# A change to a kernel

A Trainium2 kernel in Tile for eight cores. Each change is traced through the code before it is run; then its result is given, and at the end why.

## The inputs

From the reference program:

~~~python
kernel_name = 'mk_adaln_d1_jaxref_r4_4b7ff3'
_drawn_inputs = setup_float32
def setup_float32(seed: int=0):
    np.random.seed(seed)
    _w = jnp.asarray
    def _L0_attn_setup():
        import jax, jax.numpy as jnp
        import numpy as np
        B, S, D = (4, 512, 256)
        key = jax.random.key(0)
        kx, kq, kk, kv = jax.random.split(key, 4)
        bound = float(np.sqrt(6.0 / (D + D)))
        return {'x': jax.random.normal(kx, (B, S, D), dtype=jnp.float32), 'WQ': jax.random.uniform(kq, (D, D), jnp.float32, -bound, bound), 'WK': jax.random.uniform(kk, (D, D), jnp.float32, -bound, bound), 'WV': jax.random.uniform(kv, (D, D), jnp.float32, -bound, bound)}
    _L0_attn_in = _L0_attn_setup()
    def _L0_ffn_setup():
        import jax, jax.numpy as jnp
        import numpy as np
        D_MODEL = 256
        M = 64
        INNER = 16
        key = jax.random.key(0)
        ks = jax.random.split(key, 9)
        def init(k, shape, fan_in):
            bound = 1.0 / np.sqrt(fan_in)
            return jax.random.uniform(k, shape, jnp.float32, -bound, bound)
        x = jax.random.normal(ks[0], (16, 1024, D_MODEL), dtype=jnp.float32)
        Win = init(ks[1], (D_MODEL, M), D_MODEL)
        bin_ = init(ks[2], (M,), D_MODEL)
        W1 = init(ks[3], (M, INNER), 1)
        b1 = init(ks[4], (M, INNER), 1)
        W2 = init(ks[5], (M, INNER), INNER)
        b2 = init(ks[6], (M,), INNER)
        Wout = init(ks[7], (M, D_MODEL), M)
        bout = init(ks[8], (D_MODEL,), M)
        return {'x': x, 'Win': Win, 'bin_': bin_, 'W1': W1, 'b1': b1, 'W2': W2, 'b2': b2, 'Wout': Wout, 'bout': bout}
    _L0_ffn_in = _L0_ffn_setup()
    _L0_c = _w((lambda *s: np.random.randn(*s).astype(np.float32) * 0.05)(8, 256))
    _L0_wmod = _w((lambda *s: np.random.randn(*s).astype(np.float32) * 0.05)(256, 6 * 256) * 256 ** (-0.5))
    _d = {'L0_attn_x': _L0_attn_in['x'], 'L0_attn_WQ': _L0_attn_in['WQ'], 'L0_attn_WK': _L0_attn_in['WK'], 'L0_attn_WV': _L0_attn_in['WV'], 'L0_ffn_Win': _L0_ffn_in['Win'], 'L0_ffn_bin_': _L0_ffn_in['bin_'], 'L0_ffn_W1': _L0_ffn_in['W1'], 'L0_ffn_b1': _L0_ffn_in['b1'], 'L0_ffn_W2': _L0_ffn_in['W2'], 'L0_ffn_b2': _L0_ffn_in['b2'], 'L0_ffn_Wout': _L0_ffn_in['Wout'], 'L0_ffn_bout': _L0_ffn_in['bout'], 'L0_c': _L0_c, 'L0_wmod': _L0_wmod}
    _x0 = _d['L0_attn_x']
    _d['L0_attn_x'] = jax.random.normal(jax.random.fold_in(jax.random.key(0), 1), (8, 512, 256), dtype=_x0.dtype)
    del _x0
    return _d
def setup_float32(seed=0):
    import zlib
    import numpy as np
    out = dict(_drawn_inputs(seed))
    spreads = {}
    factors = {'L0_ffn_Win': 3.397, 'L0_ffn_bin_': 8.0, 'L0_ffn_W1': 3.351, 'L0_ffn_bout': 3.224}
    for name, (base, spread) in spreads.items():
        noise = np.random.default_rng([zlib.crc32(name.encode()), seed]).standard_normal(out[name].shape)
        drawn = base * np.exp(spread * noise) if base else spread * noise
        out[name] = jnp.asarray(drawn.astype(out[name].dtype))
    for name, factor in factors.items():
        out[name] = (out[name] * factor).astype(out[name].dtype)
    return out
def setup_inputs():
    return {k: jnp.asarray(v).astype(jnp.bfloat16) for k, v in setup_float32(0).items()}
~~~

## The kernel

This version passes the check below.

~~~python
from contextlib import ExitStack
import concourse.bass as bass
from concourse import mybir
from concourse.libnrt import PhysicalAddress, logical_to_physical_core_id, get_dma_mask_from_physical
F32 = mybir.dt.float32
BF = mybir.dt.bfloat16
ALU = mybir.AluOpType
ACT = mybir.ActivationFunctionType
AX = mybir.AxisListType
SHARD = ("core_a", "core_b", "hbm")
ACT_SET = "natural_log_exp_and_others"
def input_shard_spec():
    return {"L0_attn_x": (SHARD, None, None), "L0_c": (SHARD, None)}
def kernel(tc, ins, outs):
    nc = tc.nc
    out = outs[0]
    P = 128
    NT = 4
    S, D, M = 512, 256, 64
    NEG = -1.0e30
    PIECES = [slice(0, 2), slice(2, 3), slice(3, 4)]
    NDVE = 5
    NWARM = 26
    PE, DVE, AC, PL, SP = nc.tensor, nc.vector, nc.scalar, nc.gpsimd, nc.sync
    with ExitStack() as es:
        sb = es.enter_context(tc.tile_pool(name="sb", bufs=1))
        wk = es.enter_context(tc.tile_pool(name="wk", bufs=4))
        ps = es.enter_context(tc.tile_pool(name="ps", bufs=8, space=bass.MemoryType.PSUM))
        def bank(shape, dt, name):
            return ps.tile(shape, dt, name=name, tag="mm")
        def st(shape, dt, name):
            return sb.tile(shape, dt, name=name)
        every = st([P, 8, NT, D], BF, "every")
        mine = every[:, 0]
        cc = es.enter_context(tc.collective(replica_groups=[list(range(8))], shared_outs=[every[:]],
                                            sems=len(PIECES)))
        ms = ExitStack()
        ms.enter_context(tc.manual_schedule())
        x = st([P, NT, D], BF, "x")
        cT = st([P, 2], BF, "cT")
        wmod = st([P, 2, 6 * D], BF, "wmod")
        wq = st([P, 2, D], BF, "wq")
        wkk = st([P, 2, D], BF, "wkk")
        wv = st([P, 2, D], BF, "wv")
        win = st([P, 2, M], BF, "win")
        w1 = st([P, 8], BF, "w1")
        b1 = st([P, 8], BF, "b1")
        w2 = st([P, 8], BF, "w2")
        bin_ = st([P, 1], BF, "bin_")
        b2 = st([M, 1], BF, "b2")
        wout = st([M + 1, D], BF, "wout")
        xin = ins["L0_attn_x"][0].rearrange("(i p) d -> p i d", p=P)
        wmin = ins["L0_wmod"][:, :].rearrange("(p k) n -> p k n", k=2)
        def kpn(name):
            return ins[name][:, :].rearrange("(k p) n -> p k n", p=P)
        AC.dma_start(out=cT[:], in_=ins["L0_c"][0].rearrange("(p k) -> p k", k=2))
        SP.dma_start(out=x[:, 0:2, :], in_=xin[:, 0:2, :])
        AC.dma_start(out=wq[:], in_=kpn("L0_attn_WQ"))
        SP.dma_start(out=wkk[:], in_=kpn("L0_attn_WK"))
        AC.preload_act_table_set(ACT_SET)
        SP.dma_start(out=wmod[:, :, 0:512], in_=wmin[:, :, 0:512])
        SP.dma_start(out=x[:, 2:4, :], in_=xin[:, 2:4, :])
        SP.dma_start(out=wmod[:, :, 512:768], in_=wmin[:, :, 512:768])
        SP.dma_start(out=wv[:], in_=kpn("L0_attn_WV"))
        SP.dma_start(out=wmod[:, :, 768:1536], in_=wmin[:, :, 768:1536])
        SP.dma_start(out=win[:], in_=kpn("L0_ffn_Win"))
        for t, name in ((w1, "L0_ffn_W1"), (b1, "L0_ffn_b1"), (w2, "L0_ffn_W2")):
            for j in range(2):
                SP.dma_start(out=t[j * M:(j + 1) * M, :], in_=ins[name][:, j * 8:(j + 1) * 8])
        ident = st([P, P], BF, "ident")
        mask = st([P, P], BF, "mask")
        ones = st([P, P], BF, "ones")
        eps = st([P, 1], F32, "eps")
        DVE.memset(ones[:], 1.0)
        DVE.memset(mask[:], 0.0)
        DVE.memset(eps[:], 1e-5)
        PL.affine_select(out=ident[:], in_=ones[:], pattern=[[-1, P]], compare_op=ALU.is_equal,
                         fill=0.0, base=0, channel_multiplier=1)
        PL.affine_select(out=mask[:], in_=mask[:], pattern=[[-1, P]], compare_op=ALU.is_ge,
                         fill=NEG, base=0, channel_multiplier=1)
        for j in range(2):
            PL.dma_start(out=bin_[j * M:(j + 1) * M, :], in_=ins["L0_ffn_bin_"][:].unsqueeze(1))
        PL.dma_start(out=b2[:], in_=ins["L0_ffn_b2"][:].unsqueeze(1))
        PL.dma_start(out=wout[0:M, :], in_=ins["L0_ffn_Wout"][:, :])
        PL.dma_start(out=wout[M:M + 1, :], in_=ins["L0_ffn_bout"][:].unsqueeze(0))
        pw = bank([P, S], F32, "pw")
        for z in range(NWARM):
            PE.matmul(pw[:, 0:P], lhsT=ones[:], rhs=ones[:], start=True, stop=True)
        ec = st([P, 2], F32, "ec")
        sc = st([P, 2], F32, "sc")
        sch = st([P, 2], BF, "sch")
        scl = st([P, 2], BF, "scl")
        n1 = st([P, NT, D], BF, "n1")
        hT = st([P, 2, S], BF, "hT")
        qT = st([P, 2, S], BF, "qT")
        v = st([P, NT, D + 1], BF, "v")
        x2 = st([P, NT, D], BF, "x2")
        n2 = st([P, NT, D], BF, "n2")
        h2T = st([P, 2, S], BF, "h2T")
        sT = st([P, S], BF, "sT")
        gT = st([M + 1, S], BF, "gT")
        mcol = st([P, 6], F32, "mcol")
        m2col = st([P, 6], F32, "m2col")
        A = st([P, 2, D], BF, "A")
        w1f = st([P, 8], F32, "w1f")
        b1f = st([P, 8], F32, "b1f")
        nb1 = st([P, 8], F32, "nb1")
        w2f = st([P, 8], F32, "w2f")
        binf = st([P, 1], F32, "binf")
        wind = st([P, 2, P], BF, "wind")
        windc = st([P, 2, P], BF, "windc")
        id2 = st([P, M], BF, "id2")
        id2f = st([P, M], F32, "id2f")
        w2d = st([P, 8, M], BF, "w2d")
        sbb = st([P, 2], BF, "sbb")
        cst = st([P, 1], F32, "cst")
        w2b1 = st([P, 8], F32, "w2b1")
        gbias = st([M, 1], F32, "gbias")
        gbr = st([M + 1, D], BF, "gbr")
        woutg = st([M + 1, D], BF, "woutg")
        wvg = st([P, 2, D], BF, "wvg")
        sx1 = st([P, 2, 6], F32, "sx1")
        mv1 = st([P, 2, 2], F32, "mv1")
        def gate_diag(src, name):
            sg = st([P, 2], F32, "sg" + name)
            mg = st([P, 2], F32, "mg" + name)
            dgt = st([P, 2, P], BF, "dgt" + name)
            PL.tensor_scalar(sg[:], src, 0.0, 0.5, ALU.is_ge, ALU.subtract)
            PL.tensor_tensor(mg[:], src, sg[:], ALU.mult)
            PL.tensor_scalar(mg[:], mg[:], 4.0, 0.5, ALU.mult, ALU.max)
            PL.tensor_tensor(mg[:], mg[:], sg[:], ALU.mult)
            PL.tensor_tensor(dgt[:], ident[:].unsqueeze(1).broadcast_to([P, 2, P]),
                             mg[:].unsqueeze(2).broadcast_to([P, 2, P]), ALU.mult)
            return dgt
        def gate_rows(dgt, name):
            pg = bank([P, D], F32, "pg" + name)
            PE.matmul(pg[:], lhsT=ones[:], rhs=dgt[:].rearrange("p k n -> p (k n)"), start=True, stop=True)
            return pg
        def mod_cols(dst, base, n):
            for j in range(n):
                m = 0
                for k in range(2):
                    for s in (sch, scl):
                        PE.matmul(dst[:, j:j + 1], lhsT=wmod[:, k, base + j * P: base + (j + 1) * P],
                                  rhs=s[:, k:k + 1], start=(m == 0), stop=(m == 3))
                        m += 1
        def stats(srcs):
            n = len(srcs)
            sx = wk.tile([P, n, 6], F32, name="sx", tag="sx")
            mv = wk.tile([P, n, 2], F32, name="mv", tag="mv")
            for i in range(n):
                DVE.bn_stats(sx[:, i, :], srcs[i])
            for i in range(n):
                DVE.bn_aggr(mv[:, i, :], sx[:, i, :])
            return mv
        def rstd(mv, n):
            rs = wk.tile([P, n], F32, name="rs", tag="rs")
            AC.activation(rs[:], mv[:, :, 1], ACT.Ln, bias=eps[:, 0:1])
            AC.activation(rs[:], rs[:], ACT.Exp, scale=-0.5)
            return rs
        def norm1(h, mv, rs):
            for a in range(2):
                i = 2 * h + a
                DVE.tensor_scalar(n1[:, i, :], x[:, i, :], mv[:, a, 0:1], rs[:, a:a + 1], ALU.subtract, ALU.mult)
        def trans1(h):
            pt = bank([P, 2, 2, P], BF, "pth")
            for k in range(2):
                for a in range(2):
                    PE.transpose(pt[:, k, a, :], n1[:, 2 * h + a, k * P:(k + 1) * P], ident[:])
            return pt
        def evac_h(h, pt):
            cs = slice(2 * h * P, (2 * h + 2) * P)
            src = pt[:].rearrange("p k a t -> p k (a t)")
            DVE.tensor_scalar(hT[:, 0, cs], src[:, 0], mcol[:, 2:3], mcol[:, 0:1], ALU.mult, ALU.add)
            AC.activation(hT[:, 1, cs], src[:, 1], ACT.Identity, scale=mcol[:, 3:4], bias=mcol[:, 1:2])
        def qproj(h):
            cs = slice(2 * h * P, (2 * h + 2) * P)
            pq = bank([P, 2, 2 * P], F32, "pq")
            for m in range(2):
                for k in range(2):
                    PE.matmul(pq[:, m, :], lhsT=A[:, k, m * P:(m + 1) * P], rhs=hT[:, k, cs],
                              start=(k == 0), stop=(k == 1))
            AC.copy(qT[:, 0, cs], pq[:, 0, :])
            DVE.tensor_copy(qT[:, 1, cs], pq[:, 1, :])
        def vproj(h):
            pv = bank([P, 2, D], F32, "pv")
            for a in range(2):
                i = 2 * h + a
                for k in range(2):
                    PE.matmul(pv[:, a, :], lhsT=hT[:, k, i * P:(i + 1) * P], rhs=wvg[:, k, :],
                              start=(k == 0), stop=(k == 1))
            AC.copy(v[:, 2 * h:2 * h + 2, 0:D], pv[:])
        def scores(i):
            n = (i + 1) * P
            qs = slice(i * P, n)
            pS = bank([P, S], F32, "pS")
            for k in range(2):
                PE.matmul(pS[:, 0:n], lhsT=qT[:, k, qs], rhs=hT[:, k, 0:n], start=(k == 0), stop=False,
                          skip_group_check=True)
            PE.matmul(pS[:, qs], lhsT=ident[:], rhs=mask[:], start=False, stop=True, skip_group_check=True)
            mx = wk.tile([P, 1], F32, name="mx", tag="mx")
            dg = wk.tile([P, P], BF, name="dg", tag="dg")
            DVE.tensor_reduce(mx[:], pS[:, 0:n], axis=AX.X, op=ALU.max, negate=True)
            DVE.tensor_scalar(dg[:], ident[:], mx[:, 0:1], None, ALU.mult)
            return dg
        def scores_t(i):
            n = (i + 1) * P
            qs = slice(i * P, n)
            pST = bank([P, S], F32, "pST")
            for j in range(i + 1):
                js = slice(j * P, (j + 1) * P)
                for k in range(2):
                    PE.matmul(pST[:, js], lhsT=hT[:, k, js], rhs=qT[:, k, qs],
                              start=(k == 0 and j == 0), stop=False, skip_group_check=True)
            PE.matmul(pST[:, qs], lhsT=mask[:], rhs=ident[:], start=False, stop=False, skip_group_check=True)
            return pST
        def probs(i, dg, pST):
            n = (i + 1) * P
            PE.matmul(pST[:, 0:n].rearrange("p (j q) -> p j q", q=P), lhsT=ones[:],
                      rhs=dg[:].unsqueeze(1).broadcast_to([P, i + 1, P]), start=False, stop=True,
                      skip_group_check=True)
            pT = wk.tile([P, S], BF, name="pT", tag="pT")
            AC.activation(pT[:, 0:n], pST[:, 0:n], ACT.Exp, scale=1.0 / 16.0)
            return pT
        def mix(i, pT):
            po = bank([P, D + 1], F32, "po")
            for j in range(i + 1):
                js = slice(j * P, (j + 1) * P)
                PE.matmul(po[:], lhsT=pT[:, js], rhs=v[:, j, :], start=(j == 0), stop=(j == i))
            ri = wk.tile([P, 1], F32, name="ri", tag="ri")
            DVE.reciprocal(ri[:], po[:, D:D + 1])
            DVE.scalar_tensor_tensor(x2[:, i, :], po[:, 0:D], ri[:, 0:1], x[:, i, :], ALU.mult, ALU.add)
            mv = stats([x2[:, i, :]])
            return mv, rstd(mv, 1)
        def norm2(i, mv, rs):
            DVE.tensor_scalar(n2[:, i, :], x2[:, i, :], mv[:, 0, 0:1], rs[:, 0:1], ALU.subtract, ALU.mult)
        def trans2(g):
            cs = slice(2 * g * P, (2 * g + 2) * P)
            pt = bank([P, 2, 2, P], BF, "pth2")
            for a in range(2):
                for k in range(2):
                    PE.transpose(pt[:, k, a, :], n2[:, 2 * g + a, k * P:(k + 1) * P], ident[:])
            src = pt[:].rearrange("p k a t -> p k (a t)")
            AC.copy(h2T[:, 0, cs], src[:, 0])
            DVE.tensor_copy(h2T[:, 1, cs], src[:, 1])
        def sproj(g):
            cs = slice(2 * g * P, (2 * g + 2) * P)
            pss = bank([P, 2 * P], F32, "pss")
            for k in range(2):
                PE.matmul(pss[:], lhsT=windc[:, k], rhs=h2T[:, k, cs], start=(k == 0), stop=(k == 1))
            DVE.tensor_copy(sT[:, cs], pss[:])
            return pss
        def ffn_act(g, pss):
            cs = slice(2 * g * P, (2 * g + 2) * P)
            pgt = bank([M, 2 * P], F32, "pgt")
            order = [5, 0, 1, 6, 2, 3, 7, 4]
            for z, c in enumerate(order):
                r = wk.tile([P, 2 * P], BF, name="r", tag="r", bufs=8)
                if c < NDVE:
                    DVE.tensor_scalar(r[:], sT[:, cs], w1f[:, c:c + 1], nb1[:, c:c + 1], ALU.mult, ALU.max)
                else:
                    AC.activation(r[:], pss[:], ACT.Relu, scale=w1f[:, c:c + 1], bias=b1f[:, c:c + 1])
                PE.matmul(pgt[:], lhsT=w2d[:, c, :], rhs=r[:], start=(z == 0), stop=(z == 7))
            AC.activation(gT[0:M, cs], pgt[:], ACT.Identity, bias=gbias[:, 0:1])
        def resid(g):
            pf = bank([P, 2, D], F32, "pf")
            for a in range(2):
                PE.matmul(pf[:, a, :], lhsT=ident[:], rhs=x2[:, 2 * g + a, :], start=(a == 0), stop=False,
                          skip_group_check=True)
            return pf
        def final(g, pf):
            for a in range(2):
                t = 2 * g + a
                PE.matmul(pf[:, a, :], lhsT=gT[:, t * P:(t + 1) * P], rhs=woutg[:], start=False, stop=(a == 1),
                          skip_group_check=True)
            if g == 0:
                AC.copy(mine[:, 0:2, :], pf[:])
            else:
                AC.copy(mine[:, 2, :], pf[:, 0, :])
                DVE.tensor_copy(mine[:, 3, :], pf[:, 1, :])
        DVE.tensor_scalar(ec[:], cT[:], -1.0, 80.0, ALU.mult, ALU.min)
        AC.activation(ec[:], ec[:], ACT.Exp)
        mv0 = stats([x[:, 0, :], x[:, 1, :]])
        DVE.tensor_scalar(ec[:], ec[:], 1.0, None, ALU.add)
        DVE.reciprocal(ec[:], ec[:])
        DVE.tensor_tensor(sc[:], cT[:], ec[:], ALU.mult)
        DVE.tensor_copy(sch[:], sc[:])
        DVE.tensor_tensor(scl[:], sc[:], sch[:], ALU.subtract)
        rs0 = rstd(mv0, 2)
        norm1(0, mv0, rs0)
        wT = []
        for w in (wkk, wq):
            pt = bank([P, 2, D], BF, "pt")
            for k in range(2):
                for j in range(2):
                    PE.transpose(pt[:, j, k * P:(k + 1) * P], w[:, k, j * P:(j + 1) * P], ident[:])
            t = st([P, 2, D], BF, f"wT{len(wT)}")
            AC.copy(t[:], pt[:])
            wT.append(t)
        wkT, wqT = wT
        pm = bank([P, 6], F32, "pm")
        mod_cols(pm, 0, 4)
        DVE.bn_stats(sx1[:, 0, :], x[:, 2, :])
        DVE.tensor_copy(mcol[:, 0:2], pm[:, 0:2])
        DVE.tensor_scalar(mcol[:, 2:4], pm[:, 2:4], 1.0, None, ALU.add)
        pa = bank([P, 2, D], F32, "pa")
        for m in range(2):
            for j in range(2):
                PE.matmul(pa[:, m, :], lhsT=wqT[:, j, m * P:(m + 1) * P], rhs=wkT[:, j, :],
                          start=(j == 0), stop=(j == 1))
        AC.copy(A[:], pa[:])
        pt0 = trans1(0)
        evac_h(0, pt0)
        pmg = bank([P, 2], F32, "pmg")
        mod_cols(pmg, 512, 2)
        DVE.tensor_copy(mcol[:, 4:6], pmg[:])
        PL.tensor_tensor(id2[:], ident[:, 0:M], ident[:, M:2 * M], ALU.add)
        PL.tensor_copy(id2f[:], id2[:])
        PL.memset(v[:, :, D:D + 1], 1.0)
        PL.memset(gT[M:M + 1, :], 1.0)
        dgta = gate_diag(mcol[:, 4:6], "a")
        DVE.bn_stats(sx1[:, 1, :], x[:, 3, :])
        for a in range(2):
            DVE.bn_aggr(mv1[:, a, :], sx1[:, a, :])
        rs1 = rstd(mv1, 2)
        qproj(0)
        norm1(1, mv1, rs1)
        dg1 = scores(1)
        dg0 = scores(0)
        pST1 = scores_t(1)
        pST0 = scores_t(0)
        pt1 = trans1(1)
        evac_h(1, pt1)
        pga = gate_rows(dgta, "a")
        DVE.tensor_tensor(wvg[:], wv[:], pga[:].unsqueeze(1).broadcast_to([P, 2, D]), ALU.mult)
        pm2 = bank([P, 6], F32, "pm2")
        mod_cols(pm2, 768, 6)
        DVE.tensor_copy(m2col[:], pm2[:])
        DVE.tensor_scalar(m2col[:, 2:4], pm2[:, 2:4], 1.0, None, ALU.add)
        pT1 = probs(1, dg1, pST1)
        pT0 = probs(0, dg0, pST0)
        qproj(1)
        vproj(0)
        PL.tensor_copy(w2f[:], w2[:])
        PL.tensor_copy(w1f[:], w1[:])
        PL.tensor_copy(wind[:].rearrange("p k (j m) -> p k j m", j=2),
                       win[:].unsqueeze(2).broadcast_to([P, 2, 2, M]))
        PL.tensor_copy(sbb[:], m2col[:, 0:2])
        PL.tensor_tensor(windc[:], wind[:], m2col[:, 2:4].unsqueeze(2).broadcast_to([P, 2, P]), ALU.mult)
        psb = bank([P, 2], F32, "psb")
        for k in range(2):
            PE.matmul(psb[:, 0:1], lhsT=wind[:, k], rhs=sbb[:, k:k + 1], start=(k == 0), stop=(k == 1))
        DVE.tensor_tensor(binf[:], psb[:, 0:1], bin_[:], ALU.add)
        PL.tensor_scalar(b1f[:], w1f[:], binf[:, 0:1], None, ALU.mult)
        PL.tensor_tensor(b1f[:], b1f[:], b1[:], ALU.add)
        PL.tensor_scalar(nb1[:], b1f[:], -1.0, None, ALU.mult)
        PL.tensor_tensor(w2b1[:], w2f[:], b1f[:], ALU.mult)
        dgtb = gate_diag(m2col[:, 4:6], "b")
        PL.tensor_tensor(w2d[:], id2[:].unsqueeze(1).broadcast_to([P, 8, M]),
                         w2[:].unsqueeze(2).broadcast_to([P, 8, M]), ALU.mult)
        mva = mix(1, pT1)
        mvb = mix(0, pT0)
        dg3 = scores(3)
        pST3 = scores_t(3)
        dg2 = scores(2)
        pST2 = scores_t(2)
        DVE.reduce_sum(cst[:], w2b1[:, 0:NDVE], axis=AX.X)
        pc = bank([M, 1], F32, "pc")
        PE.matmul(pc[:], lhsT=id2f[:], rhs=cst[:], start=True, stop=True)
        DVE.tensor_tensor(gbias[:], pc[:], b2[:], ALU.add)
        vproj(1)
        pgb = gate_rows(dgtb, "b")
        AC.copy(gbr[:], pgb[0:M + 1, :])
        PL.tensor_tensor(woutg[:], wout[:], gbr[:], ALU.mult)
        norm2(1, *mva)
        norm2(0, *mvb)
        trans2(0)
        pT3 = probs(3, dg3, pST3)
        pT2 = probs(2, dg2, pST2)
        pss0 = sproj(0)
        mvc = mix(3, pT3)
        mvd = mix(2, pT2)
        pf0 = resid(0)
        ffn_act(0, pss0)
        norm2(3, *mvc)
        norm2(2, *mvd)
        trans2(1)
        final(0, pf0)
        pss1 = sproj(1)
        pf1 = resid(1)
        ffn_act(1, pss1)
        final(1, pf1)
        ms.close()
        for arm in tc.SwitchCoreId([mybir.EngineType.Pool, mybir.EngineType.SP], n=512):
            node = arm.node_id_4
            me = arm.logical
            first = me - me % 8
            phys = [logical_to_physical_core_id(first + r, node, trn_type="TRN2") for r in range(8)]
            root = phys[0]
            masks = [get_dma_mask_from_physical(phys[r], root) for r in range(8)]
            if me % 8:
                pa_ = PhysicalAddress.from_phys(root, node_id=node)
                for z, sl in enumerate(PIECES):
                    cc.remote_dma(every[:, me % 8, sl, :], mine[:, sl, :], remote_sem=cc.sems[z],
                                  pid=pa_.pnc, routing_id=pa_.rid, dma_engine_mask=masks[me % 8])
            else:
                cc.wait_entry_barrier(synchronizes=[every[:]])
                cnt = sum(bin(m).count("1") for m in masks[1:])
                for z, sl in enumerate(PIECES):
                    cc.wait_inc(cc.sems[z], cnt, acquire=[every[:, 1:8, sl, :]])
                for z, sl in enumerate(PIECES):
                    for i in range(sl.start, sl.stop):
                        SP.dma_start(out=out[:, i * P:(i + 1) * P, :].rearrange("r p d -> p r d"),
                                     in_=every[:, :, i, :])
~~~

## The check

Each version is built for the chip and then run in the instruction-level simulator with its race detector on. The run must end, and the outputs must be finite and agree with the reference within bounds. A version can fail by a data race, a semaphore race, a deadlock, NaN or inf, wrong values, a read of memory that it has not written, or a refusal by the build. The simulator fills memory that was never written with NaN and refuses most reads of bytes that still belong to an earlier tile. Tile gives a tile its slot at its first write; tiles of one tag take their slots in the order in which the code first writes them, while other ready work may be reordered; a deadlock over slots is found when the kernel is built. The race detector takes semaphore waits and drains, with what follows from them, as order. Queue order serves between TensorE's matmuls and transposes, except in the row-tile case below; on another engine it does not order a compute instruction's write after an earlier compute instruction's read, whatever the distance. It also counts as data races, when nothing orders them, two engines on one PSUM bank and 32-partition quadrant, reads included; two matmuls from different row tiles of one tiling mode into one bank and quadrant; and two Pool instructions in which different Q7 cores both read or both write the same 16 partitions, the cores being counted from each operand's start partition. A wait on an engine's compute instruction covers its earlier compute instructions. Most reads of SBUF or PSUM bytes last written under another tensor's name are refused, padding included.

## Change 1, to the kernel above

~~~diff
--- before.py
+++ after.py
@@ -25,7 +25,8 @@
     with ExitStack() as es:
         sb = es.enter_context(tc.tile_pool(name="sb", bufs=1))
         wk = es.enter_context(tc.tile_pool(name="wk", bufs=4))
-        ps = es.enter_context(tc.tile_pool(name="ps", bufs=8, space=bass.MemoryType.PSUM))
+        ps = es.enter_context(tc.tile_pool(name="ps", bufs=7, space=bass.MemoryType.PSUM))
+        psw = es.enter_context(tc.tile_pool(name="psw", bufs=1, space=bass.MemoryType.PSUM))
         def bank(shape, dt, name):
             return ps.tile(shape, dt, name=name, tag="mm")
         def st(shape, dt, name):
@@ -78,14 +79,11 @@
                          fill=0.0, base=0, channel_multiplier=1)
         PL.affine_select(out=mask[:], in_=mask[:], pattern=[[-1, P]], compare_op=ALU.is_ge,
                          fill=NEG, base=0, channel_multiplier=1)
-        for j in range(2):
-            PL.dma_start(out=bin_[j * M:(j + 1) * M, :], in_=ins["L0_ffn_bin_"][:].unsqueeze(1))
-        PL.dma_start(out=b2[:], in_=ins["L0_ffn_b2"][:].unsqueeze(1))
-        PL.dma_start(out=wout[0:M, :], in_=ins["L0_ffn_Wout"][:, :])
-        PL.dma_start(out=wout[M:M + 1, :], in_=ins["L0_ffn_bout"][:].unsqueeze(0))
-        pw = bank([P, S], F32, "pw")
-        for z in range(NWARM):
-            PE.matmul(pw[:, 0:P], lhsT=ones[:], rhs=ones[:], start=True, stop=True)
+        pw = psw.tile([P, S], F32, name="pw")
+        def keep_warm(n):
+            for _ in range(n):
+                PE.matmul(pw[:, 0:P], lhsT=ones[:], rhs=ones[:], start=True, stop=True)
+        keep_warm(NWARM)
         ec = st([P, 2], F32, "ec")
         sc = st([P, 2], F32, "sc")
         sch = st([P, 2], BF, "sch")
@@ -163,25 +161,28 @@
                 i = 2 * h + a
                 DVE.tensor_scalar(n1[:, i, :], x[:, i, :], mv[:, a, 0:1], rs[:, a:a + 1], ALU.subtract, ALU.mult)
         def trans1(h):
-            pt = bank([P, 2, 2, P], BF, "pth")
+            pts = []
             for k in range(2):
+                pt = bank([P, 2 * P], BF, f"pth{k}")
                 for a in range(2):
-                    PE.transpose(pt[:, k, a, :], n1[:, 2 * h + a, k * P:(k + 1) * P], ident[:])
-            return pt
-        def evac_h(h, pt):
+                    PE.transpose(pt[:, a * P:(a + 1) * P], n1[:, 2 * h + a, k * P:(k + 1) * P], ident[:])
+                pts.append(pt)
+            return pts
+        def evac_h(h, pts):
             cs = slice(2 * h * P, (2 * h + 2) * P)
-            src = pt[:].rearrange("p k a t -> p k (a t)")
-            DVE.tensor_scalar(hT[:, 0, cs], src[:, 0], mcol[:, 2:3], mcol[:, 0:1], ALU.mult, ALU.add)
-            AC.activation(hT[:, 1, cs], src[:, 1], ACT.Identity, scale=mcol[:, 3:4], bias=mcol[:, 1:2])
+            DVE.tensor_scalar(hT[:, 0, cs], pts[0][:], mcol[:, 2:3], mcol[:, 0:1], ALU.mult, ALU.add)
+            AC.activation(hT[:, 1, cs], pts[1][:], ACT.Identity, scale=mcol[:, 3:4], bias=mcol[:, 1:2])
         def qproj(h):
             cs = slice(2 * h * P, (2 * h + 2) * P)
-            pq = bank([P, 2, 2 * P], F32, "pq")
             for m in range(2):
-                for k in range(2):
-                    PE.matmul(pq[:, m, :], lhsT=A[:, k, m * P:(m + 1) * P], rhs=hT[:, k, cs],
+                pq = bank([P, 2 * P], F32, "pq")
+                for k in range(2):
+                    PE.matmul(pq[:], lhsT=A[:, k, m * P:(m + 1) * P], rhs=hT[:, k, cs],
                               start=(k == 0), stop=(k == 1))
-            AC.copy(qT[:, 0, cs], pq[:, 0, :])
-            DVE.tensor_copy(qT[:, 1, cs], pq[:, 1, :])
+                if m == 0:
+                    AC.copy(qT[:, m, cs], pq[:])
+                else:
+                    DVE.tensor_copy(qT[:, m, cs], pq[:])
         def vproj(h):
             pv = bank([P, 2, D], F32, "pv")
             for a in range(2):
@@ -198,6 +199,9 @@
                 PE.matmul(pS[:, 0:n], lhsT=qT[:, k, qs], rhs=hT[:, k, 0:n], start=(k == 0), stop=False,
                           skip_group_check=True)
             PE.matmul(pS[:, qs], lhsT=ident[:], rhs=mask[:], start=False, stop=True, skip_group_check=True)
+            return pS
+        def row_max(i, pS):
+            n = (i + 1) * P
             mx = wk.tile([P, 1], F32, name="mx", tag="mx")
             dg = wk.tile([P, P], BF, name="dg", tag="dg")
             DVE.tensor_reduce(mx[:], pS[:, 0:n], axis=AX.X, op=ALU.max, negate=True)
@@ -227,29 +231,36 @@
             for j in range(i + 1):
                 js = slice(j * P, (j + 1) * P)
                 PE.matmul(po[:], lhsT=pT[:, js], rhs=v[:, j, :], start=(j == 0), stop=(j == i))
-            ri = wk.tile([P, 1], F32, name="ri", tag="ri")
-            DVE.reciprocal(ri[:], po[:, D:D + 1])
-            DVE.scalar_tensor_tensor(x2[:, i, :], po[:, 0:D], ri[:, 0:1], x[:, i, :], ALU.mult, ALU.add)
-            mv = stats([x2[:, i, :]])
-            return mv, rstd(mv, 1)
-        def norm2(i, mv, rs):
-            DVE.tensor_scalar(n2[:, i, :], x2[:, i, :], mv[:, 0, 0:1], rs[:, 0:1], ALU.subtract, ALU.mult)
+            return po
+        def post(g, pos):
+            tiles = [2 * g + 1, 2 * g]
+            ri = wk.tile([P, 2], F32, name="ri", tag="ri")
+            for a, i in enumerate(tiles):
+                DVE.reciprocal(ri[:, a:a + 1], pos[a][:, D:D + 1])
+                DVE.scalar_tensor_tensor(x2[:, i, :], pos[a][:, 0:D], ri[:, a:a + 1], x[:, i, :], ALU.mult, ALU.add)
+            mv = stats([x2[:, i, :] for i in tiles])
+            return mv, rstd(mv, 2)
+        def norm2(g, mv, rs):
+            for a, i in enumerate([2 * g + 1, 2 * g]):
+                DVE.tensor_scalar(n2[:, i, :], x2[:, i, :], mv[:, a, 0:1], rs[:, a:a + 1], ALU.subtract, ALU.mult)
         def trans2(g):
             cs = slice(2 * g * P, (2 * g + 2) * P)
-            pt = bank([P, 2, 2, P], BF, "pth2")
-            for a in range(2):
-                for k in range(2):
-                    PE.transpose(pt[:, k, a, :], n2[:, 2 * g + a, k * P:(k + 1) * P], ident[:])
-            src = pt[:].rearrange("p k a t -> p k (a t)")
-            AC.copy(h2T[:, 0, cs], src[:, 0])
-            DVE.tensor_copy(h2T[:, 1, cs], src[:, 1])
+            pts = [bank([P, 2 * P], BF, f"ptk{k}") for k in range(2)]
+            for a in (1, 0):
+                for k in range(2):
+                    PE.transpose(pts[k][:, a * P:(a + 1) * P], n2[:, 2 * g + a, k * P:(k + 1) * P], ident[:])
+            AC.copy(h2T[:, 0, cs], pts[0][:])
+            DVE.tensor_copy(h2T[:, 1, cs], pts[1][:])
         def sproj(g):
             cs = slice(2 * g * P, (2 * g + 2) * P)
-            pss = bank([P, 2 * P], F32, "pss")
-            for k in range(2):
-                PE.matmul(pss[:], lhsT=windc[:, k], rhs=h2T[:, k, cs], start=(k == 0), stop=(k == 1))
-            DVE.tensor_copy(sT[:, cs], pss[:])
-            return pss
+            res = []
+            for z in range(2):
+                pss = bank([P, 2 * P], F32, "pss")
+                for k in range(2):
+                    PE.matmul(pss[:], lhsT=windc[:, k], rhs=h2T[:, k, cs], start=(k == 0), stop=(k == 1))
+                res.append(pss)
+            DVE.tensor_copy(sT[:, cs], res[0][:])
+            return res[1]
         def ffn_act(g, pss):
             cs = slice(2 * g * P, (2 * g + 2) * P)
             pgt = bank([M, 2 * P], F32, "pgt")
@@ -263,31 +274,31 @@
                 PE.matmul(pgt[:], lhsT=w2d[:, c, :], rhs=r[:], start=(z == 0), stop=(z == 7))
             AC.activation(gT[0:M, cs], pgt[:], ACT.Identity, bias=gbias[:, 0:1])
         def resid(g):
-            pf = bank([P, 2, D], F32, "pf")
+            pfs = []
             for a in range(2):
-                PE.matmul(pf[:, a, :], lhsT=ident[:], rhs=x2[:, 2 * g + a, :], start=(a == 0), stop=False,
-                          skip_group_check=True)
-            return pf
-        def final(g, pf):
+                pf = bank([P, D], F32, "pf")
+                PE.matmul(pf[:], lhsT=ident[:], rhs=x2[:, 2 * g + a, :], start=True, stop=False)
+                pfs.append(pf)
+            return pfs
+        def final(g, pfs):
             for a in range(2):
                 t = 2 * g + a
-                PE.matmul(pf[:, a, :], lhsT=gT[:, t * P:(t + 1) * P], rhs=woutg[:], start=False, stop=(a == 1),
-                          skip_group_check=True)
-            if g == 0:
-                AC.copy(mine[:, 0:2, :], pf[:])
-            else:
-                AC.copy(mine[:, 2, :], pf[:, 0, :])
-                DVE.tensor_copy(mine[:, 3, :], pf[:, 1, :])
-        DVE.tensor_scalar(ec[:], cT[:], -1.0, 80.0, ALU.mult, ALU.min)
+                PE.matmul(pfs[a][:], lhsT=gT[:, t * P:(t + 1) * P], rhs=woutg[:], start=False, stop=True)
+                if g == 0 or a == 0:
+                    AC.copy(mine[:, t, :], pfs[a][:])
+                else:
+                    DVE.tensor_copy(mine[:, t, :], pfs[a][:])
+        PL.tensor_scalar(ec[:], cT[:], -1.0, 80.0, ALU.mult, ALU.min)
         AC.activation(ec[:], ec[:], ACT.Exp)
+        PL.tensor_scalar(ec[:], ec[:], 1.0, None, ALU.add)
+        PL.tensor_tensor(sc[:], cT[:], ec[:], ALU.divide)
+        PL.tensor_copy(sch[:], sc[:])
+        PL.tensor_tensor(scl[:], sc[:], sch[:], ALU.subtract)
+        for j in range(2):
+            PL.dma_start(out=bin_[j * M:(j + 1) * M, :], in_=ins["L0_ffn_bin_"][:].unsqueeze(1))
+        PL.dma_start(out=b2[:], in_=ins["L0_ffn_b2"][:].unsqueeze(1))
         mv0 = stats([x[:, 0, :], x[:, 1, :]])
-        DVE.tensor_scalar(ec[:], ec[:], 1.0, None, ALU.add)
-        DVE.reciprocal(ec[:], ec[:])
-        DVE.tensor_tensor(sc[:], cT[:], ec[:], ALU.mult)
-        DVE.tensor_copy(sch[:], sc[:])
-        DVE.tensor_tensor(scl[:], sc[:], sch[:], ALU.subtract)
         rs0 = rstd(mv0, 2)
-        norm1(0, mv0, rs0)
         wT = []
         for w in (wkk, wq):
             pt = bank([P, 2, D], BF, "pt")
@@ -295,58 +306,78 @@
                 for j in range(2):
                     PE.transpose(pt[:, j, k * P:(k + 1) * P], w[:, k, j * P:(j + 1) * P], ident[:])
             t = st([P, 2, D], BF, f"wT{len(wT)}")
-            AC.copy(t[:], pt[:])
+            if wT:
+                AC.copy(t[:], pt[:])
+            else:
+                DVE.tensor_copy(t[:], pt[:])
             wT.append(t)
         wkT, wqT = wT
+        norm1(0, mv0, rs0)
         pm = bank([P, 6], F32, "pm")
         mod_cols(pm, 0, 4)
         DVE.bn_stats(sx1[:, 0, :], x[:, 2, :])
         DVE.tensor_copy(mcol[:, 0:2], pm[:, 0:2])
         DVE.tensor_scalar(mcol[:, 2:4], pm[:, 2:4], 1.0, None, ALU.add)
-        pa = bank([P, 2, D], F32, "pa")
+        pt0 = trans1(0)
         for m in range(2):
+            pa = bank([P, D], F32, "pa")
             for j in range(2):
-                PE.matmul(pa[:, m, :], lhsT=wqT[:, j, m * P:(m + 1) * P], rhs=wkT[:, j, :],
+                PE.matmul(pa[:], lhsT=wqT[:, j, m * P:(m + 1) * P], rhs=wkT[:, j, :],
                           start=(j == 0), stop=(j == 1))
-        AC.copy(A[:], pa[:])
-        pt0 = trans1(0)
-        evac_h(0, pt0)
+            if m == 0:
+                AC.copy(A[:, m], pa[:])
+                evac_h(0, pt0)
+            else:
+                DVE.tensor_copy(A[:, m], pa[:])
         pmg = bank([P, 2], F32, "pmg")
         mod_cols(pmg, 512, 2)
         DVE.tensor_copy(mcol[:, 4:6], pmg[:])
+        keep_warm(4)
+        dgta = gate_diag(mcol[:, 4:6], "a")
         PL.tensor_tensor(id2[:], ident[:, 0:M], ident[:, M:2 * M], ALU.add)
         PL.tensor_copy(id2f[:], id2[:])
         PL.memset(v[:, :, D:D + 1], 1.0)
         PL.memset(gT[M:M + 1, :], 1.0)
-        dgta = gate_diag(mcol[:, 4:6], "a")
+        PL.dma_start(out=wout[0:M, :], in_=ins["L0_ffn_Wout"][:, :])
+        PL.dma_start(out=wout[M:M + 1, :], in_=ins["L0_ffn_bout"][:].unsqueeze(0))
         DVE.bn_stats(sx1[:, 1, :], x[:, 3, :])
         for a in range(2):
             DVE.bn_aggr(mv1[:, a, :], sx1[:, a, :])
         rs1 = rstd(mv1, 2)
         qproj(0)
         norm1(1, mv1, rs1)
-        dg1 = scores(1)
-        dg0 = scores(0)
+        pS1 = scores(1)
+        pt1 = trans1(1)
+        dg1 = row_max(1, pS1)
+        evac_h(1, pt1)
+        pS0 = scores(0)
+        dg0 = row_max(0, pS0)
         pST1 = scores_t(1)
         pST0 = scores_t(0)
-        pt1 = trans1(1)
-        evac_h(1, pt1)
         pga = gate_rows(dgta, "a")
         DVE.tensor_tensor(wvg[:], wv[:], pga[:].unsqueeze(1).broadcast_to([P, 2, D]), ALU.mult)
+        qproj(1)
+        pT1 = probs(1, dg1, pST1)
+        pT0 = probs(0, dg0, pST0)
+        vproj(0)
+        pS3 = scores(3)
         pm2 = bank([P, 6], F32, "pm2")
         mod_cols(pm2, 768, 6)
         DVE.tensor_copy(m2col[:], pm2[:])
         DVE.tensor_scalar(m2col[:, 2:4], pm2[:, 2:4], 1.0, None, ALU.add)
-        pT1 = probs(1, dg1, pST1)
-        pT0 = probs(0, dg0, pST0)
-        qproj(1)
-        vproj(0)
+        dg3 = row_max(3, pS3)
         PL.tensor_copy(w2f[:], w2[:])
         PL.tensor_copy(w1f[:], w1[:])
         PL.tensor_copy(wind[:].rearrange("p k (j m) -> p k j m", j=2),
                        win[:].unsqueeze(2).broadcast_to([P, 2, 2, M]))
         PL.tensor_copy(sbb[:], m2col[:, 0:2])
         PL.tensor_tensor(windc[:], wind[:], m2col[:, 2:4].unsqueeze(2).broadcast_to([P, 2, P]), ALU.mult)
+        poa = mix(1, pT1)
+        pob = mix(0, pT0)
+        pS2 = scores(2)
+        pST3 = scores_t(3)
+        mv20, rs20 = post(0, [poa, pob])
+        dg2 = row_max(2, pS2)
         psb = bank([P, 2], F32, "psb")
         for k in range(2):
             PE.matmul(psb[:, 0:1], lhsT=wind[:, k], rhs=sbb[:, k:k + 1], start=(k == 0), stop=(k == 1))
@@ -358,32 +389,26 @@
         dgtb = gate_diag(m2col[:, 4:6], "b")
         PL.tensor_tensor(w2d[:], id2[:].unsqueeze(1).broadcast_to([P, 8, M]),
                          w2[:].unsqueeze(2).broadcast_to([P, 8, M]), ALU.mult)
-        mva = mix(1, pT1)
-        mvb = mix(0, pT0)
-        dg3 = scores(3)
-        pST3 = scores_t(3)
-        dg2 = scores(2)
+        vproj(1)
+        norm2(0, mv20, rs20)
+        pT3 = probs(3, dg3, pST3)
         pST2 = scores_t(2)
+        pT2 = probs(2, dg2, pST2)
+        trans2(0)
+        poc = mix(3, pT3)
+        pod = mix(2, pT2)
         DVE.reduce_sum(cst[:], w2b1[:, 0:NDVE], axis=AX.X)
+        pss0 = sproj(0)
         pc = bank([M, 1], F32, "pc")
         PE.matmul(pc[:], lhsT=id2f[:], rhs=cst[:], start=True, stop=True)
         DVE.tensor_tensor(gbias[:], pc[:], b2[:], ALU.add)
-        vproj(1)
+        mv21, rs21 = post(1, [poc, pod])
         pgb = gate_rows(dgtb, "b")
         AC.copy(gbr[:], pgb[0:M + 1, :])
         PL.tensor_tensor(woutg[:], wout[:], gbr[:], ALU.mult)
-        norm2(1, *mva)
-        norm2(0, *mvb)
-        trans2(0)
-        pT3 = probs(3, dg3, pST3)
-        pT2 = probs(2, dg2, pST2)
-        pss0 = sproj(0)
-        mvc = mix(3, pT3)
-        mvd = mix(2, pT2)
+        norm2(1, mv21, rs21)
+        ffn_act(0, pss0)
         pf0 = resid(0)
-        ffn_act(0, pss0)
-        norm2(3, *mvc)
-        norm2(2, *mvd)
         trans2(1)
         final(0, pf0)
         pss1 = sproj(1)
@@ -404,7 +429,7 @@
                     cc.remote_dma(every[:, me % 8, sl, :], mine[:, sl, :], remote_sem=cc.sems[z],
                                   pid=pa_.pnc, routing_id=pa_.rid, dma_engine_mask=masks[me % 8])
             else:
-                cc.wait_entry_barrier(synchronizes=[every[:]])
+                cc.wait_entry_barrier(synchronizes=[every[:, 1:8]])
                 cnt = sum(bin(m).count("1") for m in masks[1:])
                 for z, sl in enumerate(PIECES):
                     cc.wait_inc(cc.sems[z], cnt, acquire=[every[:, 1:8, sl, :]])
~~~

### Trace

**Step 1. The hunks in order.**
- PSUM pool `ps` drops from 8 to 7 slots; new pool `psw`, one slot.
- `pw` moves to `psw`; `keep_warm(n)` wraps the warm matmuls; five Pool DMAs leave the start.
- `trans1` returns two banks `pth0/1`; `evac_h` reads one per engine.
- `qproj` uses two `pq` banks.
- `scores` returns `pS`; `row_max` makes `mx`, `dg`.
- `mix` returns `po`; `post(g, pos)` does `ri`, `x2`, stats, rstd for a pair; `norm2` works on pairs.
- `trans2`: two `ptk` banks. `sproj`: two `pss` banks with the same sum. `resid`/`final`: one `pf` per tile.
- The SiLU of `cT` goes to Pool, with `ALU.divide`; `bin_`, `b2` DMAs follow it.
- `pt` evacuations are split between DVE and AC; `norm1(0)` moves after; `pa` is two banks; `keep_warm(4)`; `wout` DMAs move later.
- The attention sequence is reordered.
- The barrier takes `every[:, 1:8]`.

**Step 2. PSUM space.** Seven slots of `mm` plus one of `pw`. `pw` is `[P, S]` F32, 512*4 = 2048 bytes, one bank. The largest `mm` tile, such as `pS`, is 2048 bytes, and `po` is 257*4 = 1028. 7+1 = 8 banks, the size of PSUM.

**Step 3. Can the 7 slots deadlock?** Number the `mm` tiles by first write: 1,2 `pt`; 3 `pm`; 4,5 `pth`; 6,7 `pa`; 8 `pmg`; 9,10 `pq`; 11 `pS1`; 12,13 `pth`; 14 `pS0`; 15 `pST1`; 16 `pST0`; 17 `pga`; 18,19 `pq`; 20 `pv`; 21 `pS3`; 22 `pm2`; 23 `poa`; 24 `pob`; 25 `pS2`; 26 `pST3`; 27 `psb`; 28 `pv`; 29 `pST2`; 30,31 `ptk`; 32 `poc`; 33 `pod`; 34,35 `pss`; 36 `pc`; 37 `pgb`; 38 `pgt`; 39,40 `pf`; 41,42 `ptk`; 43,44 `pss`; 45,46 `pf`; 47 `pgt`.

Take the strict case, in which tile n reuses the slot of n-7. First trip: 8 needs 1, read by `DVE.tensor_copy(t[:], pt[:])`, long before. 11 needs 4, released by `evac_h(0, pt0)`, already written inside the `pa` loop. Middle: 22 needs 15, whose last reader is the Exp in `probs(1, dg1, pST1)`, before `mod_cols(pm2, ...)`; 30 needs 23, read in `post(0, ...)`, before `trans2(0)`; 33 needs 26, read in `probs(3, ...)`, before `mix(2, pT2)`. Late: 39 needs 32, read in `post(1, ...)`, before `resid(0)`; 42 needs 35, whose last reader is in `ffn_act(0, pss0)`, before `trans2(1)`; 46 needs 39, read in `final(0, pf0)`, before `resid(1)`; 47 needs 40, read there too.

Every release precedes the reuse in the text. Under `manual_schedule` each engine's list follows the text, so all waits point backwards and no cycle forms. With a free-list allocator, the tiles whose readers are still ahead number at most four (`poc`, `pod`, two `pss`), under 7.

**Step 4. SBUF tags, `bufs=4`.** `dg` and `mx` have four tiles each (1, 0, 3, 2), as has `pT`. `rs` has `rs0, rs1, rs20, rs21`; `ri` has two; `mv` three. None is reused. `r` has 8 slots: `ffn_act(1)` takes those of `ffn_act(0)`, whose matmul readers stand earlier.

**Step 5. Accumulation flags.** Could a `first_mm` clear another open group? The Trainium skill's PSUM page says it clears the written bits of the whole bank over the quadrants written. `pf` was one bank with two halves; now each `pf[:]` has its own `start=True` in `resid` and `start=False, stop=True` in `final`. Between them come `ptk`, in other slots, as `pf` is still live. `gT` has 65 rows, which need more than a 64-row tile, so both `pf` writes span the full row tile. `pq`, `pa`, `pss` open and close within their loops. `pST` keeps its single start at `k == 0 and j == 0`. `keep_warm(4)` touches only `pw`'s own bank, and `pw` is never read.

The transposes write 2-byte elements in pairs: `pts[k][:, a*P:(a+1)*P]` begins at byte 0 or 256, with even runs, so each element lands at its own address.

**Step 6. Two engines on one bank?** `pth0` goes to DVE and `pth1` to AC; `ptk` likewise; `res[0]` to DVE and `res[1]` to the AC Relus; `pfs[a]` to one engine each. The split banks reduce sharing. `pm`, `pm2`, `psb` are read by DVE only.

**Step 7. Pool SiLU.** `PL.tensor_scalar(ec[:], cT[:], -1.0, 80.0, ALU.mult, ALU.min)`, AC Exp, PL add, `sc = cT / ec`, which is c/(1+exp(-c)); the same value as before. All operands are in SBUF, so the ban on Pool in PSUM is not met. All start at partition 0, so each Q7 core keeps to its own 16. Is `ALU.divide` legal on Pool? The Trainium skill does not say; this is an open build risk. The alternation Pool, AC, Pool is acyclic: AC's Exp precedes `rs0` in AC's list and depends only on the `cT` load and Pool.

**Step 8. Writer before reader after the moves.** `n1` tiles 0,1: `norm1(0)` before `trans1(0)`. `A[:, 0]` by AC and `A[:, 1]` by DVE, both before `qproj(0)`. `trans1(1)` follows `norm1(1)`. `qproj(1)` follows `evac_h(1, pt1)`. `scores(3)` reads `hT[:, k, 0:512]` and `qT` tile 3, both then complete. `vproj(0)` follows `wvg`; `mix(1)` reads `v` tiles 0,1 and the ones column from `PL.memset(v...)`, earlier. `mix(3)` follows `vproj(1)`. `sproj(0)` reads `windc`, written before `psb`. `w2b1` precedes `reduce_sum`; `gbias`, with `b2` loaded, precedes `ffn_act(0)`. `wout` is loaded before `woutg`.

**Step 9. Pair order.** `post(0, [poa, pob])` uses `tiles = [1, 0]`; `poa` is `mix(1)`. `post(1, [poc, pod])` uses `[3, 2]`; `poc` is `mix(3)`. `stats` receives the same order, and `norm2` enumerates `[2*g+1, 2*g]` with `mv[:, a]`, `rs[:, a]`. `ri` is `[P, 2]`, both columns written. `trans2` stores a=0 in columns 0..127 although a=1 goes first. Matches.

**Step 10. The barrier.** `cc.wait_entry_barrier(synchronizes=[every[:, 1:8]])`. Do remote writes reach slot 0? Peers write `every[:, me % 8, sl, :]` with `me % 8` from 1 to 7 only, so slot 0 is local. No local instruction touches slots 1..7 earlier in the root. The output DMA reads `every[:, :, i, :]`: slots 1..7 are covered by `acquire=[every[:, 1:8, sl, :]]` for all three pieces first; slot 0 is written under the same tile by AC and DVE, a dependency that Tile tracks. Semaphore counts and pieces are unchanged. Whether the builder demands that the whole of `shared_outs` be named is not in the printed lines.

**Step 11. Weighing.** No certain fault was found. Residual risks are the legality of `ALU.divide` on Pool, the narrowed barrier, and a slot miscount. The riskiest new access is the output DMA's read of slot 0 without the barrier on it; the `AC.copy(mine[:, t, :], ...)` and `DVE.tensor_copy` writes to the same tile `every` give it its order. The forecast is a pass, with a build refusal as the first alternative.

Verdict before the run: it passes the check (chance of passing: 80 in 100).

### Result

The version was refused by the build.

~~~text
AssertionError: tensor_tensor on nc.gpsimd: divide with in0 dt.bfloat16, in1 dt.float32 and out dt.float32 has no Pool-engine datapath: with a floating-point out the Pool engine runs only pow, or add, subtract and mult on floating-point inputs (neuron-cc: NCC_IBIR766 "the Pool engine only supports pow/add/subtract/mult for float TensorTensor", or NCC_IXCG966 / NCC_IXCG083 when in0 is a 32- or 64-bit integer); use nc.vector.tensor_tensor
~~~

## Trying a fix

Step 7 left `ALU.divide` on Pool open, and the message closes it: `PL.tensor_tensor(sc[:], cT[:], ec[:], ALU.divide)` has in0 bfloat16 from `cT`, in1 and out float32 from `ec` and `sc`. The quotient needs a reciprocal on DVE, then a Pool multiply. No other printed line divides.

~~~diff
--- before.py
+++ after.py
@@ -292,5 +292,6 @@
         AC.activation(ec[:], ec[:], ACT.Exp)
         PL.tensor_scalar(ec[:], ec[:], 1.0, None, ALU.add)
-        PL.tensor_tensor(sc[:], cT[:], ec[:], ALU.divide)
+        DVE.reciprocal(ec[:], ec[:])
+        PL.tensor_tensor(sc[:], cT[:], ec[:], ALU.mult)
         PL.tensor_copy(sch[:], sc[:])
         PL.tensor_tensor(scl[:], sc[:], sch[:], ALU.subtract)
~~~

The message admits mult on floating-point inputs for Pool, and `DVE.reciprocal(ec[:], ec[:])` stood in the passing kernel, so the values return to that form. The new handover runs Pool, AC, Pool, DVE, Pool and closes no cycle, since the reciprocal stands before DVE's statistics of `x`. No tile or bank is added. What remains is a fault that the refusal hid, such as the narrowed barrier or a slot count; a pass is likelier. Chance of passing: 82 in 100.

The patched version passed the check.

The run confirms that the patched version builds and passes the check; it was not run on a chip. The patch cures the fault and keeps the SiLU on Pool except its Exp, which stays on `AC`, and its reciprocal. DVE's statistics of `x` now stand in its queue behind the reciprocal, which waits for the Exp and the Pool add. The place of the reciprocal before those statistics is not why no cycle closes: the starting kernel had it after them and passed. No cycle closes because each handover waits only for an instruction that stands earlier in the text. "No other printed line divides" is false: `scale=1.0 / 16.0` does, in Python. "Needs a reciprocal on DVE" is too strong: the message also admits pow on Pool with a floating-point output, untested here.

## Why change 1 failed

The deciding rule comes from the message: with a floating-point output, a Pool `tensor_tensor` runs only pow, or add, subtract and mult on floating-point inputs. The builder asserts on the instruction, before any simulation. The starting kernel was protected because it formed this value on VectorE with `DVE.reciprocal` and a multiply, and gave no divide to Pool.

On a chip. The build refuses this version, so no program exists and nothing reaches a chip.

The trace in hindsight. Step 7 reached the right line and left its legality open as a build risk. Step 11 then forecast a pass. That weighed an unanswered legality question as if it were nearly settled; the arithmetic c/(1+exp(-c)) shows the value, not that the engine has the operation.

The printed code gave a signal: every Pool `tensor_tensor` in the starting kernel uses `ALU.add` or `ALU.mult`, while this one is the only divide and replaces a VectorE reciprocal and multiply. That shows an untried operation, though the list of allowed ones appears only in the message.

Step 6 says that the `ptk` banks go "likewise", but `trans2` does the reverse of `evac_h`: `AC` copies `pts[0]` and `DVE` copies `pts[1]`. The slip is harmless, since each bank still has one reader engine. The slot numbering in step 3 recounts correctly to 47. The two remaining doubts of step 11, the narrowed barrier and the slots, stay unchanged in the patched version, which passed the check with them.

To carry over. When a change moves elementwise work to the Pool engine, check each `tensor_tensor` operation against its dtypes: by the message, a floating-point output allows only pow, or add, subtract and mult on floating-point inputs, so a divide is refused.
